# Feed-forward phase: issue order of the gate, product and high/low split steps on the Scalar and Vector engines, and spreading of the row normalisation over the inner blocks

A Trainium2 kernel in raw Bass, reviewed for correctness before it was run.

## The reference

~~~python
import numpy as np
import jax
import jax.numpy as jnp
def _softmax(x, axis=-1):
    return jax.nn.softmax(x, axis=axis)
def _gelu(x):
    return jax.nn.gelu(x, approximate=True)
def _silu(x):
    return jax.nn.silu(x)
def _sigmoid(x):
    return jax.nn.sigmoid(x)
def _layernorm(x, axis=-1, eps=1e-05):
    m = jnp.mean(x, axis=axis, keepdims=True)
    v = jnp.var(x, axis=axis, keepdims=True)
    return (x - m) / jnp.sqrt(v + eps)
def _scatter_add(tgt, idx, src, axis=0):
    return tgt.at[idx].add(src)
def _segment_sum(src, seg, n):
    return jax.ops.segment_sum(src, seg, n)
kernel_name = 'mk_hybrid_d1_jaxref_r8_db9910'
def setup_inputs(seed: int=0):
    np.random.seed(seed)
    _w = jnp.asarray
    def _L0_attn_a_setup():
        import jax, jax.numpy as jnp
        import numpy as np
        D_MODEL = 256
        NUM_HEADS = 16
        DK = D_MODEL // NUM_HEADS
        key = jax.random.key(seed)
        kx, kq, kk, kv, ko = jax.random.split(key, 5)
        s = 1.0 / np.sqrt(D_MODEL)
        return {'x': jax.random.normal(kx, (4, 256, D_MODEL), dtype=jnp.float32), 'Wq': jax.random.normal(kq, (D_MODEL, D_MODEL), dtype=jnp.float32) * s, 'Wk': jax.random.normal(kk, (D_MODEL, D_MODEL), dtype=jnp.float32) * s, 'Wv': jax.random.normal(kv, (D_MODEL, D_MODEL), dtype=jnp.float32) * s, 'Wo': jax.random.normal(ko, (D_MODEL, D_MODEL), dtype=jnp.float32) * s}
    _L0_attn_a_in = _L0_attn_a_setup()
    def _L0_attn_b_setup():
        import jax, jax.numpy as jnp
        import numpy as np
        B, L, H, NH = (2, 256, 256, 16)
        K = H // NH
        EPS = 1e-05
        SCALE = K ** (-0.5)
        def _gla(q, k, v, g):
            def step(S, xs):
                q_t, k_t, v_t, g_t = xs
                S = jnp.exp(g_t)[:, :, None] * S + k_t[:, :, None] * v_t[:, None, :]
                o_t = jnp.einsum('bk,bkv->bv', q_t, S)
                return (S, o_t)
            S0 = jnp.zeros((q.shape[0], q.shape[2], v.shape[2]), dtype=q.dtype)
            xs = (jnp.swapaxes(q, 0, 1), jnp.swapaxes(k, 0, 1), jnp.swapaxes(v, 0, 1), jnp.swapaxes(g, 0, 1))
            _, o = jax.lax.scan(step, S0, xs)
            return jnp.swapaxes(o, 0, 1)
        key = jax.random.key(seed)
        k0, k1, k2, k3, k4 = jax.random.split(key, 5)
        std = 0.02
        return {'hidden_states': jax.random.normal(k0, (B, L, H), dtype=jnp.float32), 'Wq': jax.random.normal(k1, (K, H), dtype=jnp.float32) * std, 'Wk': jax.random.normal(k2, (K, H), dtype=jnp.float32) * std, 'Wog': jax.random.normal(k3, (H, H), dtype=jnp.float32) * std, 'Wig': jax.random.normal(k4, (H, H), dtype=jnp.float32) * std, 'g_weight': jnp.ones((H,), dtype=jnp.float32)}
    _L0_attn_b_in = _L0_attn_b_setup()
    def _L0_ffn_setup():
        import jax, jax.numpy as jnp
        import numpy as np
        HIDDEN = 256
        INTER = 1024
        COMPRESSION = 128.9
        def _n_ctrl(out_size, in_size):
            return max(16, int(out_size * in_size / COMPRESSION))
        def _catmull_rom_grid(n_ctrl, n_samples):
            t = np.linspace(0.0, n_ctrl - 1.0, n_samples, dtype=np.float64)
            i = np.clip(np.floor(t).astype(np.int64), 0, n_ctrl - 2)
            f = (t - i).astype(np.float32)
            idx = np.stack([np.clip(i + k, 0, n_ctrl - 1) for k in (-1, 0, 1, 2)], axis=0)
            return (jnp.asarray(idx.astype(np.int32)), jnp.asarray(f))
        def spline_reconstruct(control_points, out_size, in_size):
            n = out_size * in_size
            idx, f = _catmull_rom_grid(control_points.shape[0], n)
            p0, p1, p2, p3 = (control_points[idx[0]], control_points[idx[1]], control_points[idx[2]], control_points[idx[3]])
            f2 = f * f
            f3 = f2 * f
            w = 0.5 * (2.0 * p1 + (p2 - p0) * f + (2.0 * p0 - 5.0 * p1 + 4.0 * p2 - p3) * f2 + (3.0 * p1 - p0 - 3.0 * p2 + p3) * f3)
            return w.reshape(out_size, in_size)
        key = jax.random.key(seed)
        k0, k1, k2, k3 = jax.random.split(key, 4)
        hidden_states = jax.random.normal(k0, (4, 256, HIDDEN), dtype=jnp.float32)
        gate_cp = jax.random.normal(k1, (_n_ctrl(INTER, HIDDEN),), dtype=jnp.float32) * 0.02
        up_cp = jax.random.normal(k2, (_n_ctrl(INTER, HIDDEN),), dtype=jnp.float32) * 0.02
        down_cp = jax.random.normal(k3, (_n_ctrl(HIDDEN, INTER),), dtype=jnp.float32) * 0.02
        return {'hidden_states': hidden_states, 'gate_cp': gate_cp, 'up_cp': up_cp, 'down_cp': down_cp}
    _L0_ffn_in = _L0_ffn_setup()
    _d = {'L0_attn_a_x': _L0_attn_a_in['x'], 'L0_attn_a_Wq': _L0_attn_a_in['Wq'], 'L0_attn_a_Wk': _L0_attn_a_in['Wk'], 'L0_attn_a_Wv': _L0_attn_a_in['Wv'], 'L0_attn_a_Wo': _L0_attn_a_in['Wo'], 'L0_attn_b_Wq': _L0_attn_b_in['Wq'], 'L0_attn_b_Wk': _L0_attn_b_in['Wk'], 'L0_attn_b_Wog': _L0_attn_b_in['Wog'], 'L0_attn_b_Wig': _L0_attn_b_in['Wig'], 'L0_attn_b_g_weight': _L0_attn_b_in['g_weight'], 'L0_ffn_gate_cp': _L0_ffn_in['gate_cp'], 'L0_ffn_up_cp': _L0_ffn_in['up_cp'], 'L0_ffn_down_cp': _L0_ffn_in['down_cp']}
    _x0 = _d['L0_attn_a_x']
    _d['L0_attn_a_x'] = jax.random.normal(jax.random.fold_in(jax.random.key(seed), 1), (16, 256, 256), dtype=_x0.dtype)
    del _x0
    return _d
def reference(L0_attn_a_x, L0_attn_a_Wq, L0_attn_a_Wk, L0_attn_a_Wv, L0_attn_a_Wo, L0_attn_b_Wq, L0_attn_b_Wk, L0_attn_b_Wog, L0_attn_b_Wig, L0_attn_b_g_weight, L0_ffn_gate_cp, L0_ffn_up_cp, L0_ffn_down_cp):
    def _L0_attn_a_ref(x, Wq, Wk, Wv, Wo):
        import jax, jax.numpy as jnp
        import numpy as np
        D_MODEL = 256
        NUM_HEADS = 16
        DK = D_MODEL // NUM_HEADS
        B, S, D = x.shape
        H, dk = (NUM_HEADS, DK)
        q = (x @ Wq.T).reshape(B, S, H, dk).transpose(0, 2, 1, 3)
        k = (x @ Wk.T).reshape(B, S, H, dk).transpose(0, 2, 1, 3)
        v = (x @ Wv.T).reshape(B, S, H, dk).transpose(0, 2, 1, 3)
        scores = jnp.einsum('bhqd,bhkd->bhqk', q, k) / jnp.sqrt(jnp.float32(dk))
        causal = jnp.tril(jnp.ones((S, S), dtype=bool))
        scores = jnp.where(causal, scores, jnp.finfo(scores.dtype).min)
        probs = jax.nn.softmax(scores, axis=-1)
        attn = jnp.einsum('bhqk,bhkd->bhqd', probs, v)
        attn = attn.transpose(0, 2, 1, 3).reshape(B, S, D)
        return attn @ Wo.T
    def _L0_attn_b_ref(hidden_states, Wq, Wk, Wog, Wig, g_weight):
        import jax, jax.numpy as jnp
        import numpy as np
        B, L, H, NH = (2, 256, 256, 16)
        K = H // NH
        EPS = 1e-05
        SCALE = K ** (-0.5)
        def _gla(q, k, v, g):
            def step(S, xs):
                q_t, k_t, v_t, g_t = xs
                S = jnp.exp(g_t)[:, :, None] * S + k_t[:, :, None] * v_t[:, None, :]
                o_t = jnp.einsum('bk,bkv->bv', q_t, S)
                return (S, o_t)
            S0 = jnp.zeros((q.shape[0], q.shape[2], v.shape[2]), dtype=q.dtype)
            xs = (jnp.swapaxes(q, 0, 1), jnp.swapaxes(k, 0, 1), jnp.swapaxes(v, 0, 1), jnp.swapaxes(g, 0, 1))
            _, o = jax.lax.scan(step, S0, xs)
            return jnp.swapaxes(o, 0, 1)
        x = hidden_states
        q = x @ Wq.T
        k_sig = jax.nn.sigmoid(x @ Wk.T)
        q = jax.nn.silu(q) * SCALE
        gf = jax.nn.log_sigmoid(-k_sig)
        o = _gla(q, k_sig, x, gf)
        go = o @ Wog.T + x @ Wig.T
        rms = o * jax.lax.rsqrt(jnp.mean(o * o, axis=-1, keepdims=True) + EPS) * g_weight
        return rms * go * jax.nn.sigmoid(go)
    def _L0_ffn_ref(hidden_states, gate_cp, up_cp, down_cp):
        import jax, jax.numpy as jnp
        import numpy as np
        HIDDEN = 256
        INTER = 1024
        COMPRESSION = 128.9
        def _n_ctrl(out_size, in_size):
            return max(16, int(out_size * in_size / COMPRESSION))
        def _catmull_rom_grid(n_ctrl, n_samples):
            t = np.linspace(0.0, n_ctrl - 1.0, n_samples, dtype=np.float64)
            i = np.clip(np.floor(t).astype(np.int64), 0, n_ctrl - 2)
            f = (t - i).astype(np.float32)
            idx = np.stack([np.clip(i + k, 0, n_ctrl - 1) for k in (-1, 0, 1, 2)], axis=0)
            return (jnp.asarray(idx.astype(np.int32)), jnp.asarray(f))
        def spline_reconstruct(control_points, out_size, in_size):
            n = out_size * in_size
            idx, f = _catmull_rom_grid(control_points.shape[0], n)
            p0, p1, p2, p3 = (control_points[idx[0]], control_points[idx[1]], control_points[idx[2]], control_points[idx[3]])
            f2 = f * f
            f3 = f2 * f
            w = 0.5 * (2.0 * p1 + (p2 - p0) * f + (2.0 * p0 - 5.0 * p1 + 4.0 * p2 - p3) * f2 + (3.0 * p1 - p0 - 3.0 * p2 + p3) * f3)
            return w.reshape(out_size, in_size)
        gate_w = spline_reconstruct(gate_cp, INTER, HIDDEN)
        up_w = spline_reconstruct(up_cp, INTER, HIDDEN)
        down_w = spline_reconstruct(down_cp, HIDDEN, INTER)
        gate = jnp.einsum('bsh,ih->bsi', hidden_states, gate_w)
        up = jnp.einsum('bsh,ih->bsi', hidden_states, up_w)
        inter = jax.nn.silu(gate) * up
        return jnp.einsum('bsi,hi->bsh', inter, down_w)
    x = L0_attn_a_x
    x = x + _L0_attn_a_ref(_layernorm(x, axis=-1), L0_attn_a_Wq, L0_attn_a_Wk, L0_attn_a_Wv, L0_attn_a_Wo)
    x = x + _L0_ffn_ref(_layernorm(x, axis=-1), L0_ffn_gate_cp, L0_ffn_up_cp, L0_ffn_down_cp)
    x = x + _L0_attn_b_ref(_layernorm(x, axis=-1), L0_attn_b_Wq, L0_attn_b_Wk, L0_attn_b_Wog, L0_attn_b_Wig, L0_attn_b_g_weight)
    x = x + _L0_ffn_ref(_layernorm(x, axis=-1), L0_ffn_gate_cp, L0_ffn_up_cp, L0_ffn_down_cp)
    return x
_drawn_inputs = setup_inputs
def setup_inputs(seed=0):
    import zlib
    import numpy as np
    out = dict(_drawn_inputs(seed))
    spreads = {'L0_attn_b_g_weight': (1.0, 0.2)}
    factors = {'L0_attn_b_Wog': 2.934}
    for name, (base, spread) in spreads.items():
        noise = np.random.default_rng([zlib.crc32(name.encode()), seed]).standard_normal(out[name].shape)
        drawn = base * np.exp(spread * noise) if base else spread * noise
        out[name] = jnp.asarray(drawn.astype(out[name].dtype))
    for name, factor in factors.items():
        out[name] = (out[name] * factor).astype(out[name].dtype)
    return out
~~~

## The kernel before

This version passed the check below.

Parts that the change does not touch are left out, as marked.

~~~python
from contextlib import ExitStack
import numpy as np
import concourse.bass as bass
from concourse import mybir
ACT = mybir.ActivationFunctionType
ALU = mybir.AluOpType
AX = mybir.AxisListType
F32 = mybir.dt.float32
F32R = mybir.dt.float32r
BF16 = mybir.dt.bfloat16
P = 128
B = 16
S = 256
D = 256
NT = B * S // P
TB = S // P
CT = D // P
H = 16
DK = D // H
HH = 8
NP = H // 2
EPS = 1e-5
NEG = -3.0e38
INTER = 1024
MT = INTER // P
N_CTRL = 2033
WIN = 6
FRONT = 2
BACK = 3
N_CP = FRONT + N_CTRL + BACK
NF = 42
NFX = 3 * NF
NB = 14
FSTEP = P + 1
FROWS = 3 * FSTEP
KG = 16
GROUPS = (0, 16, 32, 64, 96)
CROSS = 48
NEAR = (64, 96)
GR = 112
AM = 3 * P
GROW = 2.0 ** 60
BIG = 3.0e38
LEAD = 2
LAG = 4
BEHIND = 3
WDN = D + 4
HALF = 64
K_S = 3 * DK
K_ST = K_S + 2
PR = HH // 2
# ... lines 52 to 113 left out
def build(nc, x, a_wq, a_wk, a_wv, a_wo, b_wq, b_wk, b_wog, b_wig, g_weight, cpw_in, psi_in, feat_in, mom_in,
          starts, out):
    outer = ExitStack()
    with outer:
        def sb(name, shape, dt, where=outer):
            return where.enter_context(nc.sbuf_tensor(name, shape, dt))
        sems = {}
        def sem(name):
            sems[name] = outer.enter_context(nc.semaphore(name))
            return sems[name]
        bank = [outer.enter_context(nc.psum_tensor(f"bank{n}", [P, 512], F32)) for n in range(4)]
        pair_a = outer.enter_context(nc.psum_tensor("pair_a", [P, 2, 512], F32))
        pair_b = outer.enter_context(nc.psum_tensor("pair_b", [P, 2, 512], F32))
# ... lines 127 to 129 left out
        X = sb("X", [P, NT, D], F32)
# ... lines 131 to 154 left out
        fve = sb("fve", [P, 2 * TB], F32)
        frs = sb("frs", [P, 2 * TB], F32)
        fnegm = sb("fnegm", [P, 2 * TB], F32)
        fnmr = sb("fnmr", [P, 2 * TB], F32)
        spline = sb("spline", [P, 3 * MT, D], F32)
        wnat = spline[:, 0:6 * CT, :].rearrange("p (w o) c -> p w o c", w=6)
# ... lines 161 to 167 left out
        with ExitStack() as at:
            stack = sb("stack", [P, 2, 2, PR, 2, S], F32R, at)
            wq, wk = ((sb(n + "_hi", [P, CT, D], F32R, at), sb(n + "_lo", [P, CT, D], F32R, at))
                      for n in ("wq", "wk"))
            xn = sb("xn", [P, TB, D], F32, at)
            cpw = sb("cpw", [P, 3, MT, WIN], F32, at)
            cx = sb("cx", [P, 2, MT, 3, NF], F32R, at)
# ... lines 175 to 180 left out
            V = sb("V", [P, 2, TB, H, 32], F32, at)
# ... lines 182 to 190 left out
        with ExitStack() as ft:
            stk = sb("stk", [P, 2, MT, 2 * S], F32R, ft)
            xr = sb("xr", [P, 2 * TB, D], F32, ft)
            fs = sb("fs", [P, 2, 3, 2 * S], F32R, ft)
            gact = sb("gact", [P, 2, 2 * S], F32, ft)
# ... lines 196 to 220 left out
        wdx = nc.dram_tensor("wdx", [INTER + 1, D], F32, kind="Internal").ap()
        fx = nc.dram_tensor("fx", [2, 3 * FROWS + P, 2 * S], F32, kind="Internal").ap()
# ... lines 223 to 262 left out
        N_STACK = 6
        a_stk = [counted(f"a_stk{h}", 16 * N_STACK) for h in range(2)]
        a_md = [counted(f"a_md{h}", 64) for h in range(2)]
        passed_dve, passed_pool = sem("passed_dve"), sem("passed_pool")
        passed_act, passed_sp = sem("passed_act"), sem("passed_sp")
        s_out = sem("out_stored")
        def ffn_semaphores():
# ... lines 270 to 275 left out
            f.dve = [f.bn, f.mv, f.nm, f.ve, f.xl, f.ml, f.up, f.il, f.res]
            f.rs, f.mr = own("rs", 1), own("mr", 1)
            f.pool = [f.rs, f.mr]
            f.xn, f.xh, f.mh = own("xn", 4), own("xh", CT), own("mh", 1)
            f.si, f.ih = own("si", MT), own("ih", MT)
            f.act = [f.xn, f.xh, f.mh, f.si, f.ih]
            f.xT, f.mp = own("xT", CT), own("mp", 1)
            f.gp, f.upp, f.dp = own("gp", MT), own("upp", MT), own("dp", MT + 1)
            f.pe = [f.xT, f.mp, f.gp, f.upp, f.dp]
            f.xw, f.mw, f.ld = own("xw", 64), own("mw", 32), own("ld", 16 * MT)
            f.sp = [f.xw, f.mw, f.ld]
            return f
        f_ = ffn_semaphores()
        def gla_semaphores():
# ... lines 290 to 295 left out
            f.dve = [f.bn, f.mv, f.nm, f.ve, f.xl, f.sf, f.rc, f.sb, f.qd, f.kd, f.am, f.vs]
            f.rs, f.mr = own("rs"), own("mr")
            f.rr, f.mu, f.res = own("rr"), own("mu", 2), own("res")
            f.pool = [f.rs, f.mr, f.rr, f.mu, f.res]
            f.xn, f.xh, f.gh, f.qs, f.kt, f.ks = own("xn", 2), own("xh"), own("gh"), own("qs"), own("kt"), own("ks")
            f.dt, f.de = own("dt"), own("de")
            f.wh, f.sq, f.rm, f.gs = own("wh"), own("sq", 2), own("rm", 2), own("gs")
            f.act = [f.xn, f.xh, f.gh, f.qs, f.kt, f.ks, f.dt, f.de, f.wh, f.sq, f.rm, f.gs]
            f.xT, f.qk, f.xw, f.ap, f.gi, f.o = own("xT"), own("qk"), own("xw"), own("ap"), own("gi"), own("o", 2)
            f.pe = [f.xT, f.qk, f.xw, f.ap, f.gi, f.o]
            return f
        g_ = gla_semaphores()
        def lead(eng, owned):
            for s in owned:
                eng.sem_inc(s, LEAD * per[s.name])
        def upto(s, b, k):
            return per[s.name] * (b + LEAD) + k
# ... lines 313 to 329 left out
        PAIRS = B // 2
        READY = (4, 7, 10)
# ... lines 332 to 356 left out
        def _(sp):
# ... lines 358 to 368 left out
            def stack_half(b, u, h, after_use=True):
                sp.wait_ge(a_qkh, upto(a_qkh, b, h + 1))
                sp.sem_inc(passed_sp, 1)
                sp.wait_ge(a_qkl, upto(a_qkl, b, h + 1))
                sp.sem_inc(passed_sp, 1)
                if after_use:
                    sp.wait_ge(a_stp, upto(a_stp, b - 2, 4 * h + 4))
# ... lines 376 to 408 left out
            def period(b, j, u, prev=True, nxt=True, nxt2=True, nxt3=True):
                if not isinstance(b, int) or b < B - 4:
                    ahead = bass.ds(TB * (b + 4), TB)
                    sp.dma_start(X[:, ahead, :], x_t[:, ahead, :]).then_inc(s_x[3], 16)
                max_rows(b, u, 1)
# ... lines 414 to 465 left out
            def store(g):
                sp.wait_ge(f_.res, upto(f_.res, g + PAIRS, 2))
                sp.dma_start(out_t[:, bass.ds(2 * TB * g, 2 * TB), :],
                             X[:, bass.ds(2 * TB * g, 2 * TB), :]).then_inc(s_out, 16)
            def load_gla_constants():
                sp.wait_ge(a_res, upto(a_res, B - 1, 1))
# ... lines 472 to 498 left out
        def _(pool):
# ... lines 500 to 521 left out
            def mask(b, p):
                pool.wait_ge(a_e, upto(a_e, b, p + 1))
                pool.sem_inc(passed_pool, 1)
                diag = prob[:, p % 4, :, 0:2 * P].rearrange("p h (t q) -> p h t q", t=2)
                pool.affine_select(out=diag, in_=diag, compare_op=ALU.is_ge, fill=0.0, base=0,
# ... lines 527 to 566 left out
            def ffn(base):
                def rstd4(g):
                    pool.wait_ge(f_.ve, upto(f_.ve, base + g, 1))
                    pool.wait_ge(f_.xn, upto(f_.xn, base + g - 1, 4))
                    pool.tensor_tensor(frs[:, :], fve[:, :], half_neg[:, :], ALU.pow).then_inc(f_.rs, 1)
                    pool.wait_ge(f_.rs, upto(f_.rs, base + g, 1))
                    pool.tensor_tensor(fnmr[:, :], fnegm[:, :], frs[:, :], ALU.mult).then_inc(f_.mr, 1)
                def period(g, u, prev=True, nxt=True, nxt2=True, nxt3=True):
                    if nxt3:
                        rstd4(g + 3)
                return rstd4, run_pairs(period)
            def g_rstd(n, u):
                pool.wait_ge(g_.ve, upto(g_.ve, n, 1))
                pool.tensor_tensor(rs[:, u, :], ve[:, u, :], half_neg[:, 0:TB], ALU.pow).then_inc(g_.rs, 1)
                pool.wait_ge(g_.rs, upto(g_.rs, n, 1))
                pool.tensor_tensor(nmr[:, u, :], negm[:, u, :], rs[:, u, :], ALU.mult).then_inc(g_.mr, 1)
            def g_rr(n):
                pool.wait_ge(g_.vs, upto(g_.vs, n, 1))
# ... lines 585 to 590 left out
            def g_residual(n):
# ... lines 592 to 594 left out
                pool.wait_ge(g_.mu, upto(g_.mu, n, 2))
                pool.sem_inc(passed_pool, 1)
                tok = X[:, bass.ds(TB * n, TB), :]
                pool.tensor_tensor(tok, tok, rms, ALU.add).then_inc(g_.res, 1)
            def gla():
# ... lines 600 to 633 left out
        def _(pe):
# ... lines 635 to 649 left out
            def turn_x(b, u):
                pe.wait_ge(a_xn, upto(a_xn, b, 2))
                for c in range(CT):
                    for t in range(TB):
                        i = pe.transpose(bank_t[:, S * c + P * t:S * c + P * t + P], xn[:, t, P * c:P * c + P], ident[:, :])
                i.then_inc(a_xT, 1)
            def proj_qk(b, u, h):
# ... lines 657 to 886 left out
            def ffn(base, tail, first):
                def turn_in(g, c, dst):
                    pe.wait_ge(f_.xn, upto(f_.xn, base + g, 4))
                    for t in range(2 * TB):
                        i = pe.transpose(dst[:, P * t:P * t + P], xr[:, t, P * c:P * c + P],
                                         ident[:, :])
                    i.then_inc(f_.xT, 1)
                def moments(g, dst):
                    pe.wait_ge(s_moml, 1)
# ... lines 896 to 912 left out
                def period(g, u, prev=True, nxt=True, nxt2=True, nxt3=True):
                    for m in range(MT):
# ... lines 915 to 922 left out
                        if not prev:
                            first(m)
                        if m == BEHIND and nxt2:
                            moments(g + 2, bank_t)
                        if m == MT - 1 and nxt3:
                            pe.wait_ge(f_.ml, upto(f_.ml, base + g + 2, 1))
                            turn_in(g + 3, 0, bank_t)
                            turn_in(g + 3, 1, bank_p)
                        if m >= BEHIND or prev:
                            down(g if m >= BEHIND else g - 1, (m - BEHIND) % MT)
                        if not nxt:
                            tail(m)
                def run():
                    run_pairs(period)(pe)
                    for m in range(MT - BEHIND, MT):
                        down(PAIRS - 1, m)
                return turn_in, moments, run
            def g_turn(n, u, dst=bank_t):
                pe.wait_ge(g_.xn, upto(g_.xn, n, 2))
                pe.wait_ge(g_.xl, upto(g_.xl, n - 1, 1))
                for c in range(CT):
                    for t in range(TB):
                        i = pe.transpose(dst[:, S * c + P * t:S * c + P * t + P], gx[u][:, t, P * c:P * c + P],
                                         ident[:, :])
                i.then_inc(g_.xT, 1)
            def g_project(n, u):
                pe.wait_ge(g_.xl, upto(g_.xl, n, 1))
# ... lines 950 to 1036 left out
            def last_output_used(m):
                if m == BEHIND:
                    pe.wait_ge(g_.rm, upto(g_.rm, B - 1, 2))
                    pe.wait_ge(g_.gs, upto(g_.gs, B - 1, 1))
            def last_attention(m):
# ... lines 1042 to 1046 left out
                if m == 2:
                    pe.wait_ge(a_res, upto(a_res, B - 2, 1))
                    proj_out(B - 1)
                if m == BEHIND:
                    pe.wait_ge(s_wdl, 4)
                if m == MT - 1:
# ... lines 1053 to 1065 left out
        def _(act):
# ... lines 1067 to 1095 left out
            def exps(b, p):
                act.wait_ge(a_stp, upto(a_stp, b, p + 1))
                act.wait_ge(a_pv, upto(a_pv, b, p - 3))
                act.activation(prob[:, p % 4], pair_a[:, :, P:4 * P], ACT.Exp,
                               scale=DK ** -0.5).then_inc(a_e, 1)
            def copy_o(b, h):
                act.wait_ge(a_pv, upto(a_pv, b, 4 * h + 4))
# ... lines 1103 to 1130 left out
                dst = wdn[:, 0, c, 1:D + 1].rearrange("p (k m s) -> p m k s", m=MT, s=2)
                act.activation(dst[:, blocks], src[:, :, :, 3::4], ACT.Copy).then_inc(s_wdn, 1)
                if n == 3:
                    act.wait_ge(s_wdn, 4)
                    act.activation(wdn[:, 0, :, 0:1], wdn[:, 0, :, D:D + 1], ACT.Copy).then_inc(s_wdn, 1)
            def high_down(n):
                act.wait_ge(s_wd, 256)
                rows = slice(2 * n, 2 * n + 2)
                act.activation(wd_hi[:, rows, :], wd_lo[:, rows, :].bitcast(F32), ACT.Copy).then_inc(s_wdh, 1)
            act.wait_ge(s_const, 5)
            for b in range(2):
                copy_xT(b, b, False)
                copy_qk(b, 0, b > 0)
                copy_qk(b, 1, b > 0)
                if b == 0:
                    copy_v(0, 0)
                if b == 1:
                    high_factors(0)
                    high_factors(1)
            def period(b, j, u, prev=True, nxt=True, nxt2=True, nxt3=True):
                for p in range(NP):
                    exps(b, p)
                    if isinstance(b, int) and b == 0:
                        if p < 4:
                            store_factors(p)
                        if p > 5:
                            store_down(p - 6)
                    if isinstance(b, int) and b == 1 and p < 2:
                        spread_rows(2 * p)
                        spread_rows(2 * p + 1)
                    if isinstance(b, int) and b == 1 and p == 4:
                        act.wait_ge(s_mom, 16)
                        act.activation(mom_hi[:, :, :], mom[:, :, :], ACT.Copy).then_inc(s_momh, 1)
                    if p == 7 and nxt2 and not nxt3:
                        f1_normalise(0)
                    if nxt and not nxt2:
                        if p in (2, 3):
                            f1_high_x(0, p - 2, (bank_t, bank_p)[p - 2])
                        if p == 5:
                            f1_high_moments(0, bank_p)
                        if p == 6:
                            f1_normalise(1)
                    if not nxt:
                        if p in (1, 7):
                            for c in range(CT):
                                f1_high_x(1 + p // 4, c, pair_b[:, c, :])
                        if p == 3:
                            f1_high_moments(1, pair_b[:, 0, :])
                        if p == 4:
                            f1_normalise(2)
                        if p in (2, 4, 6, 7):
                            high_down((p - 1) // 2)
                    if p == 0:
                        if prev:
                            copy_o(b - 1, 1)
                    if p == 2 and nxt2:
                        copy_xT(b + 2, u)
                    if p == 3:
                        if nxt2:
                            copy_qk(b + 2, 0)
                        if prev:
                            copy_att(b - 1)
                    if p == 4:
                        copy_o(b, 0)
                        if nxt:
                            copy_v(b + 1, 1 - u)
                    if p == 5 and nxt2:
                        copy_qk(b + 2, 1)
            attention = period
            def ffn(base, tail, first):
                def normalise4(g):
                    act.wait_ge(f_.mr, upto(f_.mr, base + g, 1))
                    act.wait_ge(f_.xT, upto(f_.xT, base + g - 1, CT))
                    act.sem_inc(passed_act, 1)
                    for t in range(2 * TB):
                        act.activation(xr[:, t, :], X[:, bass.ds(2 * TB * g + t, 1), :], ACT.Identity,
                                       bias=fnmr[:, t:t + 1], scale=frs[:, t:t + 1]).then_inc(f_.xn, 1)
                def high_x(g, c, src):
                    act.wait_ge(f_.xT, upto(f_.xT, base + g, c + 1))
                    act.wait_ge(f_.xw, upto(f_.xw, base + g - 1, 64))
                    act.activation(fs[:, 0, c, :], src[:, :], ACT.Copy).then_inc(f_.xh, 1)
                def high_moments(g, src):
                    act.wait_ge(f_.mp, upto(f_.mp, base + g, 1))
                    act.wait_ge(f_.mw, upto(f_.mw, base + g - 1, 32))
                    act.activation(fs[:, 0, CT, :], src[:, :], ACT.Copy).then_inc(f_.mh, 1)
                def silu(g, m):
                    act.wait_ge(f_.gp, upto(f_.gp, base + g, m + 1))
                    act.wait_ge(f_.up, upto(f_.up, base + g, m - 1))
                    act.activation(gact[:, m % 2, :], pair_a[:, m % 2, :], ACT.Silu).then_inc(f_.si, 1)
                def high_inner(g, m):
                    act.wait_ge(f_.up, upto(f_.up, base + g, m + 1))
                    if m < LAG:
                        act.wait_ge(f_.dp, upto(f_.dp, base + g - 1, m + 1 + MT - LAG + (m == LAG - 1)))
                    else:
                        act.wait_ge(f_.dp, upto(f_.dp, base + g, m + 1 - LAG))
                    act.activation(in_hi[:, m % LAG, :], inter[:, m % 2, :], ACT.Copy).then_inc(f_.ih, 1)
                def period(g, u, prev=True, nxt=True, nxt2=True, nxt3=True):
                    for m in range(MT):
                        if not prev:
                            first(m)
                        if m or prev:
                            high_inner(g if m else g - 1, (m - 1) % MT)
                        silu(g, m)
                        if m == BEHIND and nxt2:
                            high_moments(g + 2, bank_t)
                        if m == 5 and nxt3:
                            normalise4(g + 3)
                        if m == MT - 1 and nxt3:
                            high_x(g + 3, 0, bank_t)
                            high_x(g + 3, 1, bank_p)
                        if not nxt:
                            tail(m)
                def run():
                    run_pairs(period)(act)
                    high_inner(PAIRS - 1, MT - 1)
                return normalise4, high_x, high_moments, run
            def g_high_turned(n, u, src=bank_t):
                act.wait_ge(g_.xT, upto(g_.xT, n, 1))
                act.wait_ge(g_.gi, upto(g_.gi, n - 2, 1))
                act.activation(gT_hi[:, u], src[:, :].rearrange("p (c t) -> p c t", c=CT),
                               ACT.Copy).then_inc(g_.xh, 1)
            def g_high_x(n, u):
                act.wait_ge(g_.xn, upto(g_.xn, n, 2))
                act.wait_ge(g_.o, upto(g_.o, n - 2, 2))
                act.activation(val[:, u, :, 0:D], gx[u], ACT.Copy).then_inc(g_.gh, 1)
            def g_norm(n, u):
                act.wait_ge(g_.mr, upto(g_.mr, n, 1))
                act.wait_ge(g_.xT, upto(g_.xT, n - 2, 1))
                act.wait_ge(g_.gh, upto(g_.gh, n - 2, 1))
                act.sem_inc(passed_act, 1)
                for t in range(TB):
                    act.activation(gx[u][:, t, :], X[:, bass.ds(TB * n + t, 1), :], ACT.Identity,
                                   bias=nmr[:, u, t:t + 1], scale=rs[:, u, t:t + 1]).then_inc(g_.xn, 1)
            def g_activate(n, u):
                g_project_used(n, u)
                g_decay_tanh(n, u)
                g_decays(n, u)
            def g_project_used(n, u):
                act.wait_ge(g_.qk, upto(g_.qk, n, 1))
                act.wait_ge(g_.kd, upto(g_.kd, n - 2, 1))
                act.activation(kt, bank_p[0:GR, S:2 * S], ACT.Tanh, scale=0.5).then_inc(g_.kt, 1)
                act.activation(qs[:, u], bank_p[0:GR, 0:S], ACT.Silu).then_inc(g_.qs, 1)
            def g_decay_tanh(n, u):
                act.wait_ge(g_.kt, upto(g_.kt, n, 1))
                act.activation(dt, kt, ACT.Tanh, bias=quarter[0:GR, :], scale=0.25).then_inc(g_.dt, 1)
                act.activation(ks[:, u], kt, ACT.Copy, bias=0.5 * KG ** -0.5, scale=0.5 * KG ** -0.5).then_inc(g_.ks, 1)
            def g_decays(n, u):
                act.wait_ge(g_.dt, upto(g_.dt, n, 1))
                for rows, cut in (((0, 32), P), ((32, CROSS), 0), ((NEAR[0], GR), 64)):
                    to, of = dec[rows[0]:rows[1], u], dt[rows[0]:rows[1]]
                    if cut:
                        to, of = (v.rearrange("p (w s) -> p w s", s=cut)[:, :, 1:] for v in (to, of))
                    i = act.activation(to, of, ACT.Copy, bias=0.5, scale=-0.5)
                i.then_inc(g_.de, 1)
            def g_high_values(n, u):
                act.wait_ge(g_.xw, upto(g_.xw, n, 1))
                act.wait_ge(g_.o, upto(g_.o, n - 2, 2))
                act.activation(val[:, u, :, D:2 * D], pair_a[:, 1, :].rearrange("p (t c) -> p t c", t=TB),
                               ACT.Copy).then_inc(g_.wh, 1)
            def g_squares(n, u):
                act.wait_ge(g_.vs, upto(g_.vs, n - 1, 1))
                for q in range(TB):
                    act.wait_ge(g_.o, upto(g_.o, n, q + 1))
                    if q:
                        act.wait_ge(g_.sq, upto(g_.sq, n, 1))
                    else:
                        act.wait_ge(g_.sq, upto(g_.sq, n - 1, 2))
                    act.activation(junk[:, :], out_bank(u, q)[:, 0:D], ACT.Square,
                                   accum_out=ssq[:, q:q + 1]).then_inc(g_.sq, 1)
            def g_gate(n, u):
                act.wait_ge(g_.mu, upto(g_.mu, n - 1, 2))
                for q in range(TB):
                    i = act.activation(gact_o[:, q, :], out_bank(u, q)[:, D:2 * D], ACT.Silu)
                i.then_inc(g_.gs, 1)
            def g_normalise(n, u):
                act.wait_ge(g_.rr, upto(g_.rr, n, 1))
                act.wait_ge(g_.res, upto(g_.res, n - 1, 1))
                for q in range(TB):
                    act.activation(rms[:, q, :], out_bank(u, q)[:, 0:D], ACT.Copy,
                                   scale=rr[:, q:q + 1]).then_inc(g_.rm, 1)
            def gla():
                g_high_x(0, 0)
# ... lines 1313 to 1370 left out
        def _(dve):
# ... lines 1372 to 1376 left out
            def stats(b, u):
                for t in range(TB):
                    dve.bn_stats(st[:, u, t, :], X[:, bass.ds(TB * b + t, 1), :]).then_inc(a_bn, 1)
                dve.wait_ge(a_bn, upto(a_bn, b, TB))
                dve.sem_inc(passed_dve, 1)
                for t in range(TB):
                    dve.bn_aggr(mv[:, u, t, :], st[:, u, t, :]).then_inc(a_mv, 1)
                dve.wait_ge(a_mv, upto(a_mv, b, 2))
                dve.tensor_scalar(ve[:, u, :], mv[:, u, :, 1], EPS, None, ALU.add).then_inc(a_ve, 1)
            def normalise(b, u):
                dve.wait_ge(a_rs, upto(a_rs, b, 1))
                dve.wait_ge(a_xT, upto(a_xT, b - 1, 1))
                for t in range(TB):
                    dve.tensor_scalar(xn[:, t, :], X[:, bass.ds(TB * b + t, 1), :], mv[:, u, t, 0:1],
                                      rs[:, u, t:t + 1], ALU.subtract, ALU.mult).then_inc(a_xn, 1)
            def low_weights(n):
# ... lines 1393 to 1455 left out
            def residual(b):
                dve.wait_ge(a_y, upto(a_y, b, 1))
                tok = X[:, bass.ds(TB * b, TB), :]
                dve.tensor_tensor(tok, bank_p[:, :].rearrange("p (t c) -> p t c", t=TB), tok,
                                  ALU.add).then_inc(a_res, 1)
# ... lines 1461 to 1528 left out
                    if p == 4 and nxt2 and not nxt3:
                        dve.wait_ge(a_res, upto(a_res, 5, 1))
                        f1_stats(0)
                    if isinstance(b, int) and b == 1 and p == 5:
                        dve.wait_ge(s_momh, 1)
                        dve.tensor_tensor(mom_lo[:, :, :], mom[:, :, :], mom_hi[:, :, :].bitcast(F32),
                                          ALU.subtract).then_inc(s_moml, 1)
                    if not nxt:
                        if p in (1, 7):
                            for c in range(CT):
                                f1_low_x(1 + p // 4, c, pair_b[:, c, :])
                        if p == 3:
                            f1_low_moments(1, pair_b[:, 0, :])
                        if p == 0:
                            f1_stats(2)
                        if p in (2, 4, 6, 7):
                            low_down((p - 1) // 2)
            attention = period
            def low_down(n):
                dve.wait_ge(s_wdh, n + 1)
                rows = slice(2 * n, 2 * n + 2)
                dve.tensor_tensor(wd_lo[:, rows, :], wd_lo[:, rows, :].bitcast(F32), wd_hi[:, rows, :].bitcast(F32),
                                  ALU.subtract).then_inc(s_wdl, 1)
            def ffn(base, tail, first, late):
                def stats2(g, h):
                    for t in range(TB * h, TB * h + TB):
                        dve.bn_stats(fst[:, t, :], X[:, bass.ds(2 * TB * g + t, 1), :]).then_inc(f_.bn, 1)
                def mean_rest(g):
                    dve.wait_ge(f_.bn, upto(f_.bn, base + g, 4))
                    dve.sem_inc(passed_dve, 1)
                    for t in range(2 * TB):
                        dve.bn_aggr(fmv[:, t, :], fst[:, t, :]).then_inc(f_.mv, 1)
                    dve.wait_ge(f_.mv, upto(f_.mv, base + g, 4))
                    dve.wait_ge(f_.mr, upto(f_.mr, base + g - 1, 1))
                    dve.tensor_scalar(fnegm[:, :], fmv[:, :, 0], -1.0, None, ALU.mult).then_inc(f_.nm, 1)
                    dve.tensor_scalar(fve[:, :], fmv[:, :, 1], EPS, None, ALU.add).then_inc(f_.ve, 1)
                def stats4(g):
                    stats2(g, 0)
                    stats2(g, 1)
                    mean_rest(g)
                def low_x(g, c, src):
                    dve.wait_ge(f_.xh, upto(f_.xh, base + g, c + 1))
                    dve.tensor_tensor(fs[:, 1, c, :], src[:, :], fs[:, 0, c, :].bitcast(F32),
                                      ALU.subtract).then_inc(f_.xl, 1)
                def low_moments(g, src):
                    dve.wait_ge(f_.mh, upto(f_.mh, base + g, 1))
                    dve.tensor_tensor(fs[:, 1, CT, :], src[:, :], fs[:, 0, CT, :].bitcast(F32),
                                      ALU.subtract).then_inc(f_.ml, 1)
                def gated(g, m):
                    dve.wait_ge(f_.upp, upto(f_.upp, base + g, m + 1))
                    dve.wait_ge(f_.si, upto(f_.si, base + g, m + 1))
                    dve.wait_ge(f_.ih, upto(f_.ih, base + g, m - 1))
                    dve.tensor_tensor(inter[:, m % 2, :], gact[:, m % 2, :], pair_b[:, m % 2, :],
                                      ALU.mult).then_inc(f_.up, 1)
                def low_inner(g, m):
                    dve.wait_ge(f_.ih, upto(f_.ih, base + g, m + 1))
                    dve.tensor_tensor(in_lo[:, m % LAG, :], inter[:, m % 2, :], in_hi[:, m % LAG, :].bitcast(F32),
                                      ALU.subtract).then_inc(f_.il, 1)
                def residual2(g, h):
                    dve.wait_ge(f_.dp, upto(f_.dp, base + g, MT + h))
                    tok = X[:, bass.ds(2 * TB * g + TB * h, TB), :]
                    dve.tensor_tensor(tok, (bank_o, bank_y)[h][:, :].rearrange("p (t c) -> p t c", t=TB), tok,
                                      ALU.add).then_inc(f_.res, 1)
                def period(g, u, prev=True, nxt=True, nxt2=True, nxt3=True):
                    for m in range(MT):
                        if not prev:
                            first(m)
                        if m == BEHIND - 1 and prev:
                            residual2(g - 1, 0)
                            residual2(g - 1, 1)
                        if m or prev:
                            low_inner(g if m else g - 1, (m - 1) % MT)
                        gated(g, m)
                        if m == BEHIND and nxt2:
                            low_moments(g + 2, bank_t)
                        if nxt3:
                            if m < 2:
                                stats2(g + 3, m)
                            if m == 2:
                                mean_rest(g + 3)
                        if m == MT - 1 and nxt3:
                            low_x(g + 3, 0, bank_t)
                            low_x(g + 3, 1, bank_p)
                        if not nxt:
                            tail(m)
                def run():
                    run_pairs(period)(dve)
                    low_inner(PAIRS - 1, MT - 1)
                    late()
                    residual2(PAIRS - 1, 0)
                    residual2(PAIRS - 1, 1)
                return stats4, stats2, mean_rest, low_x, low_moments, run
            def g_stats(n, u):
                for t in range(TB):
                    dve.bn_stats(st[:, u, t, :], X[:, bass.ds(TB * n + t, 1), :]).then_inc(g_.bn, 1)
                dve.wait_ge(g_.bn, upto(g_.bn, n, TB))
                dve.sem_inc(passed_dve, 1)
                for t in range(TB):
                    dve.bn_aggr(mv[:, u, t, :], st[:, u, t, :]).then_inc(g_.mv, 1)
                dve.wait_ge(g_.mv, upto(g_.mv, n, TB))
                dve.tensor_scalar(negm[:, u, :], mv[:, u, :, 0], -1.0, None, ALU.mult).then_inc(g_.nm, 1)
                dve.tensor_scalar(ve[:, u, :], mv[:, u, :, 1], EPS, None, ALU.add).then_inc(g_.ve, 1)
            def g_low_turned(n, u, src=bank_t):
                dve.wait_ge(g_.xh, upto(g_.xh, n, 1))
                dve.wait_ge(g_.gi, upto(g_.gi, n - 2, 1))
                dve.tensor_tensor(gT_lo[:, u], src[:, :].rearrange("p (c t) -> p c t", c=CT),
                                  gT_hi[:, u].bitcast(F32), ALU.subtract).then_inc(g_.xl, 1)
            def g_scans(n, u):
                dve.wait_ge(g_.de, upto(g_.de, n, 1))
                dve.wait_ge(g_.kd, upto(g_.kd, n - 1, 1))
                dve.tensor_tensor_scan(fq, dec[:, u], win[:, 0], 0.0, ALU.mult, ALU.add).then_inc(g_.sf, 1)
                dve.tensor_tensor_scan(fk[0:CROSS, S - 2::-1], win[0:CROSS, 1, S - 2::-1], dec[0:CROSS, u, S - 1:0:-1],
                                       0.0, ALU.add, ALU.mult).then_inc(g_.sb, 1)
            def g_decayed(n, u):
                dve.wait_ge(g_.sf, upto(g_.sf, n, 1))
                for h in range(2):
                    near = slice(NEAR[h], NEAR[h] + KG)
                    f, t = (v[near].rearrange("p (t h s) -> p h t s", h=2, s=64)[:, h] for v in (fk, fq))
                    i = dve.reciprocal(f, t)
                i.then_inc(g_.rc, 1)
                dve.wait_ge(g_.qs, upto(g_.qs, n, 1))
                dve.wait_ge(g_.ap, upto(g_.ap, n - 1, 1))
                dve.tensor_tensor(qk[:, 0], qs[:, u], fq, ALU.mult).then_inc(g_.qd, 1)
                dve.wait_ge(g_.sb, upto(g_.sb, n, 1))
                dve.wait_ge(g_.ks, upto(g_.ks, n, 1))
                dve.wait_ge(g_.rc, upto(g_.rc, n, 1))
                dve.tensor_tensor(qk[:, 1], ks[:, u], fk, ALU.mult).then_inc(g_.kd, 1)
            def g_masked(n):
                dve.wait_ge(g_.ap, upto(g_.ap, n, 1))
                dve.wait_ge(g_.o, upto(g_.o, n - 1, 2))
                dve.scalar_tensor_tensor(out=am, in0=pair_a[:, 0, 0:AM], scalar=BIG, in1=causal01[:, :], op0=ALU.min,
                                         op1=ALU.mult).then_inc(g_.am, 1)
            def g_mean_square(n):
                dve.wait_ge(g_.sq, upto(g_.sq, n, 2))
                dve.wait_ge(g_.rr, upto(g_.rr, n - 1, 1))
                dve.tensor_scalar(vs[:, :], ssq[:, :], 1.0 / D, EPS, ALU.mult, ALU.add).then_inc(g_.vs, 1)
            def first_decays():
                dve.wait_ge(s_gload, 32)
                dve.wait_ge(s_gc, 5)
                g_scans(0, 0)
                g_decayed(0, 0)
            def gla():
                dve.wait_ge(f_.res, upto(f_.res, PAIRS - 1, 2))
# ... lines 1672 to 1695 left out
            def gla_start(m):
# ... lines 1697 to 1701 left out
                if m == 2:
                    dve.wait_ge(g_.xn, upto(g_.xn, 0, 2))
                    g_stats(2, 0)
                if m == 3:
# ... lines 1706 to 1708 left out
            def last_residual(m):
                if m == 0:
                    dve.wait_ge(g_.res, upto(g_.res, B - 3, 1))
                if m == BEHIND:
                    dve.wait_ge(g_.res, upto(g_.res, B - 1, 1))
            def last_attention(m):
# ... lines 1715 to 1728 left out
def kernel(**inputs):
# ... lines 1730 to 1748 left out
    args = [nc.dram_tensor(n, a.shape, mybir.dt.from_np(a.dtype), kind="ExternalInput").ap()
            for n, a in arrays.items()]
    result = nc.dram_tensor("result", (B, S, D), F32, kind="ExternalOutput").ap()
# ... lines 1752 to 1754 left out
~~~

## The change

The feed-forward loop should keep TensorE fed by issuing the work that frees its PSUM banks first. In each inner block the Scalar engine now runs the SiLU of block m before the high-part copy of block m-1, and the Vector engine forms the gated product of block m before the low part of block m-1. The four normalisation activations for pair g+3, formerly one burst at block 5, are issued one per block from block 3 to block 6. The arithmetic and the semaphore counts per period stay the same.

~~~diff
--- before.py
+++ after.py
@@ -1197,15 +1197,18 @@
                     if p == 5 and nxt2:
                         copy_qk(b + 2, 1)
             attention = period
             def ffn(base, tail, first):
+                def normalise_tile(g, t):
+                    if t == 0:
+                        act.wait_ge(f_.mr, upto(f_.mr, base + g, 1))
+                        act.wait_ge(f_.xT, upto(f_.xT, base + g - 1, CT))
+                        act.sem_inc(passed_act, 1)
+                    act.activation(xr[:, t, :], X[:, bass.ds(2 * TB * g + t, 1), :], ACT.Identity,
+                                   bias=fnmr[:, t:t + 1], scale=frs[:, t:t + 1]).then_inc(f_.xn, 1)
                 def normalise4(g):
-                    act.wait_ge(f_.mr, upto(f_.mr, base + g, 1))
-                    act.wait_ge(f_.xT, upto(f_.xT, base + g - 1, CT))
-                    act.sem_inc(passed_act, 1)
                     for t in range(2 * TB):
-                        act.activation(xr[:, t, :], X[:, bass.ds(2 * TB * g + t, 1), :], ACT.Identity,
-                                       bias=fnmr[:, t:t + 1], scale=frs[:, t:t + 1]).then_inc(f_.xn, 1)
+                        normalise_tile(g, t)
                 def high_x(g, c, src):
                     act.wait_ge(f_.xT, upto(f_.xT, base + g, c + 1))
                     act.wait_ge(f_.xw, upto(f_.xw, base + g - 1, 64))
                     act.activation(fs[:, 0, c, :], src[:, :], ACT.Copy).then_inc(f_.xh, 1)
@@ -1227,15 +1230,15 @@
                 def period(g, u, prev=True, nxt=True, nxt2=True, nxt3=True):
                     for m in range(MT):
                         if not prev:
                             first(m)
+                        silu(g, m)
                         if m or prev:
                             high_inner(g if m else g - 1, (m - 1) % MT)
-                        silu(g, m)
                         if m == BEHIND and nxt2:
                             high_moments(g + 2, bank_t)
-                        if m == 5 and nxt3:
-                            normalise4(g + 3)
+                        if BEHIND <= m < BEHIND + 2 * TB and nxt3:
+                            normalise_tile(g + 3, m - BEHIND)
                         if m == MT - 1 and nxt3:
                             high_x(g + 3, 0, bank_t)
                             high_x(g + 3, 1, bank_p)
                         if not nxt:
@@ -1595,11 +1598,11 @@
                             first(m)
                         if m == BEHIND - 1 and prev:
                             residual2(g - 1, 0)
                             residual2(g - 1, 1)
+                        gated(g, m)
                         if m or prev:
                             low_inner(g if m else g - 1, (m - 1) % MT)
-                        gated(g, m)
                         if m == BEHIND and nxt2:
                             low_moments(g + 2, bank_t)
                         if nxt3:
                             if m < 2:
~~~

## The check

The check is the build for the chip, then a run in the instruction-level simulator with its race detector on. The run must end, and the outputs must be finite and agree with the reference within bounds. The ways it can end:

A. it passes
B. a data race: two accesses to the same memory (SBUF, PSUM or DRAM) that nothing orders, a PSUM bank conflict among them
C. a semaphore race: a wait that different increments can meet, or an increment or clear that is not ordered with a wait and can change what the wait sees
D. deadlock or hang: instructions wait on each other for ever, whether the build finds the cycle, the simulator stops, or the run times out
E. NaN or inf turns up in an output or on the way
F. wrong values: finite, but they differ from the reference by more than the check allows
G. a read of memory that was never written or still holds another tile's data, or an access out of bounds
H. the build refuses the kernel: no space, an operand or instruction that the hardware rules do not allow, or a check of the builder such as low-precision accumulation
I. the chip stops the program with an error

## The review, before the run

**Deadlock.** `silu(g, m)` waits for `gp` m+1 and `up` m-1, which is `gated(m-2)`. `gated(m)` waits for `si` m+1 and `ih` m-1, which is `high_inner(m-2)`, issued by ACT one block earlier. `high_inner(m-1)` needs `gated(m-1)`, which needs only `high_inner(m-3)`. TensorE's `down(m-3)` needs `low_inner(m-3)`, issued in DVE block m-2. No cycle.

At the wrap, `gated(g, 0)` waits for `ih` at -1, which is `high_inner(g-1, 6)`, issued in the previous block 7. The final `high_inner` and `low_inner` stay after the loop.

**Earlier normalisation.** ACT now waits for `f_.mr` of g+3 at block 3 instead of block 5. `mean_rest(g + 3)` runs in DVE block 2. It depends on `residual2(g-1)`, hence on `down(g-1, 7)` in PE block 2, and on `high_inner(1)` in ACT block 2. Pool's `rstd4(g+3)` needs `xn` of g+2, finished a period earlier. In the second FFN, PE's `first(3)` already needs ACT's last `rm` and `gs` before it issues `moments`. ACT's last GLA work therefore precedes this wait.

**Counts.** `xn` still rises by 4 per pair and `passed_act` by 1. Consumers wait for all four.

**`xr`, `frs`, `fnmr`.** The tile-0 wait on `xT` of g+2 protects all four `xr` tiles. Pool rewrites `frs` only after `upto(f_.xn, base + g - 1, 4)`, so the longer read window is covered. Safe.

**`gact`, `pair_a`, `pair_b`, `in_hi`, `in_lo`.** The `up`, `si` and `dp` waits are unchanged and still name the right blocks. Safe.

**`inter`, two slots: the weak place.** `gated(m)` writes `inter[:, m % 2, :]`. That slot was last read by `high_inner(m-2)` on ACT and by `low_inner(m-2)` on DVE. `dve.wait_ge(f_.ih, upto(f_.ih, base + g, m - 1))` covers the ACT reader. No wait names the DVE reader, whose semaphore is `il`.

In the old order this was covered indirectly. `low_inner(m-2)` preceded `gated(m-1)` on DVE, so `up` m implied that it had finished. `high_inner(m-1)` waited for that `up`, and `low_inner(m-1)` waited for the resulting `ih` m before `gated(m)` was issued.

The new order moves `low_inner(m-1)`, and with it the `ih` m wait, behind `gated(m)`. For m = 5 the DVE stream is `gated(4)`, `low_inner(3)`, `gated(5)`. `low_inner(3)` reads `inter[1]` and `gated(5)` writes `inter[1]`. The waits between them are:
- `upp` 6: no visible PE wait in that path reaches `low_inner(3)`, and the last `down` before it should need only low parts up to block 1.
- `si` 6: implies `gated(3)`.
- `ih` 4: implies `high_inner(3)`.

None implies that `low_inner(3)` has completed. Block 3 escapes because the `mv` wait in `mean_rest` lies between; blocks 5, 6 and 7 have nothing.

Only DVE issue order separates the read from the write. The Trainium skill's VectorE page says that the drain between operations is not a visibility fence, though the case it measures is read-after-write. The kernel itself guards same-engine reuse elsewhere: `g_norm` waits for ACT's own `gh` before rewriting `gx[u]`, and `g_scans` waits for DVE's own `kd` before rewriting `fq`. That suggests the detector demands a completed wait for a rewrite after a read too. The missing line would be a wait on `f_.il` at m-1 in `gated`.

If the detector accepts in-order streaming for a write after a read, the values come out right, since the arithmetic is untouched.

**Shapes, dtypes, memory.** No new operands or allocations, and `normalise_tile` uses the same slices as before.

Least trust: the reuse of `inter` between `low_inner(m-2)` and `gated(m)`.

A 33%, B 57%, C 2%, D 4%, E 1%, F 1%, G 1%, H 1%, I 0%

Forecast: B.

## The result

The version failed with a data race.

~~~text
RaceCondition: Single-core race (core 0)
WRITE(inter) without proper synchronization with prior op READ(inter) which is DVE instruction #577, but this WRITE is only synchronized with DVE instructions through #575.
Prior Instruction I-10119 : DVE TensorTensor wait:S[f_ih]>=17 out=[dt.float32r@in_lo_set:[[2048, 128], [1, 512]]] in=[dt.float32@inter_set:[[1024, 128], [1, 512]], dt.float32@in_hi_set:[[2048, 128], [1, 512]]] op=AluOpType.subtract  update:S[f_il]++1
Current Instruction I-10128 : DVE TensorTensor wait:S[f_ih]>=17 out=[dt.float32@inter_set:[[1024, 128], [1, 512]]] in=[dt.float32@gact_set:[[1024, 128], [1, 512]], dt.float32@pair_b_set:[[1024, 128], [1, 512]]] op=AluOpType.mult  update:S[f_up]++1
~~~

## The repair

A later version passed the same check. Against the failing version:

~~~diff
--- before.py
+++ after.py
@@ -1575,18 +1575,19 @@
                                       ALU.subtract).then_inc(f_.xl, 1)
                 def low_moments(g, src):
                     dve.wait_ge(f_.mh, upto(f_.mh, base + g, 1))
                     dve.tensor_tensor(fs[:, 1, CT, :], src[:, :], fs[:, 0, CT, :].bitcast(F32),
                                       ALU.subtract).then_inc(f_.ml, 1)
                 def gated(g, m):
                     dve.wait_ge(f_.upp, upto(f_.upp, base + g, m + 1))
                     dve.wait_ge(f_.si, upto(f_.si, base + g, m + 1))
                     dve.wait_ge(f_.ih, upto(f_.ih, base + g, m - 1))
+                    dve.wait_ge(f_.il, upto(f_.il, base + g, m - 1))
                     dve.tensor_tensor(inter[:, m % 2, :], gact[:, m % 2, :], pair_b[:, m % 2, :],
                                       ALU.mult).then_inc(f_.up, 1)
                 def low_inner(g, m):
                     dve.wait_ge(f_.ih, upto(f_.ih, base + g, m + 1))
                     dve.tensor_tensor(in_lo[:, m % LAG, :], inter[:, m % 2, :], in_hi[:, m % LAG, :].bitcast(F32),
                                       ALU.subtract).then_inc(f_.il, 1)
                 def residual2(g, h):
                     dve.wait_ge(f_.dp, upto(f_.dp, base + g, MT + h))
                     tok = X[:, bass.ds(2 * TB * g + TB * h, TB), :]
~~~

## Why

**The fault.** `inter` has two slots, indexed `m % 2`, so `gated(m)` overwrites the slot that holds block m-2. That slot has two readers: `high_inner` of block m-2 on ACT, counted by `ih`, and `low_inner` of block m-2 on DVE, counted by `il`. The function `gated` waits only for the first: `dve.wait_ge(f_.ih, upto(f_.ih, base + g, m - 1))`.

**Why the old order passed.** DVE issued `low_inner(m-1)` before `gated(m)`.
- `low_inner(m-1)` waits for `ih` m, which comes from `high_inner(m-1)`.
- `high_inner(m-1)` waits for `up` m, which comes from `gated(m-1)`.
- `gated(m-1)` stood behind `low_inner(m-2)` in the DVE stream.

The completion of `gated(m-1)` therefore vouched for the earlier read. No line stated this order; it followed from the position of one call.

**What the change did.** `gated(g, m)` now comes before `low_inner(g if m else g - 1, (m - 1) % MT)`. The wait for `ih` m now comes after the write it used to protect. `gated(m-1)` also now precedes `low_inner(m-2)`, so even a wait on its `up` would no longer cover the read.

**The message.** Both instructions show `S[f_ih]>=17`. Take `own("ih", MT)` as 8 increments per pair and `LEAD` as 2. Then 17 is 8 × (0 + 2) + 1, that is, pair index 0 with k = 1.
- The subtract writing `in_lo` is `low_inner`, whose k is m + 1, so m = 0.
- The multiply writing `inter` is `gated`, whose k is m - 1, so m = 2.

Both use slot 0. This is the first reuse of a slot in the first pair. There `prev` should be false (the peeling code is left out), so no `residual2` falls between them.

The same threshold admits both instructions. It lets the read start and says nothing about its end. No wait of `gated(2)` reaches the end of that read:
- `si` at 3 comes from `silu(2)`, which waited for `up` at 1, hence `gated(0)`.
- `ih` at 1 comes from `high_inner(0)`, which also waited for `up` at 1.
- `upp` at 3 comes from TensorE, whose waits are left out; the report shows that it does not reach the read either.

The read is DVE instruction #577 and the write is ordered only through #575.

**The repair.** It adds `dve.wait_ge(f_.il, upto(f_.il, base + g, m - 1))` to `gated`. For this trip, with `il` also taken as 8 per pair (its declaration is left out), it waits for `il` at 17, the increment that `low_inner(0)` makes on completion.

The same line covers the wrap. At m = 0 it asks for `low_inner` block 6 of the pair before, and at m = 1 for block 7. It cannot deadlock, because `low_inner(m-2)` is issued in block m-1, ahead of `gated(m)`.

This is a cure: the writer now waits for its second reader by name, and the new issue order stays. The existing `ih` wait stays and names the ACT reader, though `low_inner(m-2)`, earlier in the DVE stream, has already waited for the same count. The swap of `silu` and `high_inner` and the spread of `normalise_tile` have no part in the fault. The repair leaves both as they are, and that version passed.

**Not settled.** Which instruction #575 is cannot be counted out, since the code called through `first` is only partly shown. The report gives one pair. Several other blocks seem to lack the same order in the visible code, but no run shows them one by one.

## On a chip

The run does not settle harm on a chip: the read is issued first on the same in-order engine, so wrong values look unlikely. The Trainium skill's VectorE page says the drain between operations is no visibility fence, but the stale data it measures is read-after-write, not a write after a read. What is shown is the checker's objection to an unordered reuse.

## The review in hindsight

The review was right on the cause and the letter. The deciding step was to list both readers of `inter` and note that "No wait names the DVE reader, whose semaphore is `il`". It then showed how the old order had covered that reader, and it named the missing wait that the repair adds.

Its list of exposed blocks is incomplete. It worked out m = 5 and closed with "blocks 5, 6 and 7 have nothing", but the report is block 2 of the first pair. There the visible period code has only `stats2`, which contains no wait, and the call `first(2)`, whose body is left out, between `low_inner(0)` and `gated(2)`; the report shows that neither orders the read.

Block 4 is no better: in a pair with `prev` and `nxt` true, at most `low_moments` stands between, and its `mh` wait does not visibly reach `low_inner(2)`. The escape it gave for block 3 also holds only when `nxt3` is true, since `period` calls `mean_rest` only then. Running the argument from m = 0 would have found the first failing trip.

## What to carry to other kernels

When two calls on one engine are swapped, list every reader of each buffer that the moved call writes, those on the same engine included, and find the wait that covers each. A wait inside the call that now comes later no longer protects the one that now comes first. In this check, issue order on VectorE did not count as ordering a rewrite after a read; a wait on the reader's own completion semaphore did.
